# A change to a kernel

A Trainium2 kernel in Tile. Each change is traced through the code before it is run; then its result is given, and at the end why.

## The inputs

From the reference program:

~~~python
kernel_name = 'mk_sandwich_d1_jaxref_r4_adb6c4'
~~~

The reference program's inputs, by name, type and shape:

~~~text
L0_attn_hidden_states: float32 [4, 1024, 256]
L0_attn_attention_mask: float32 [4, 256]
L0_attn_rel_embeddings: float32 [128, 256]
L0_attn_Wq: float32 [256, 256]
L0_attn_bq: float32 [256]
L0_attn_Wk: float32 [256, 256]
L0_attn_bk: float32 [256]
L0_attn_Wv: float32 [256, 256]
L0_attn_bv: float32 [256]
L0_attn_Wo: float32 [256, 256]
L0_attn_bo: float32 [256]
L0_attn_ln_scale: float32 [256]
L0_attn_ln_bias: float32 [256]
L0_ffn_W1: float32 [8, 256, 1024]
L0_ffn_b1: float32 [8, 1024]
L0_ffn_W2: float32 [8, 1024, 256]
L0_ffn_b2: float32 [8, 256]
L0_ffn_Wr: float32 [256, 8]
L0_ffn_br: float32 [8]
~~~

## The kernel

This version passes the check below. Parts that the changes do not touch are left out, as marked.

~~~python
import math
from contextlib import ExitStack
import concourse.bass as bass
import concourse.tile as tile
from concourse import mybir
from concourse._compat import with_exitstack
F32 = mybir.dt.float32
AF = mybir.ActivationFunctionType
ALU = mybir.AluOpType
AX = mybir.AxisListType
PSUM = bass.MemoryType.PSUM
DRAM = bass.MemoryType.DRAM
P = 128
B, S, C = 4, 1024, 256
NH, D = 16, 16
HP = 32
NG = 4
GH = 4
NT = S // P
NTOK = B * S
SPAN = 64
E, FF = 8, 1024
NFC = FF // P
KC = C // P
W = 512
WIN = 3 * P
TW = 255
TC, TP = P, P
HI, LO = 55, 455
QB = 4
# ... lines 31 to 36 left out
SLOTS = E * NTOK + NTOK
I32 = mybir.dt.int32
SCALE = 1.0 / math.sqrt(D * 3)
# ... lines 40 to 47 left out
):
# ... lines 49 to 51 left out
    const = ctx.enter_context(tc.tile_pool(name="const", bufs=1))
    small = ctx.enter_context(tc.tile_pool(name="small", bufs=4))
    ident = const.tile([P, P], F32, name="ident")
# ... lines 55 to 57 left out
    hbm = ctx.enter_context(tc.tile_pool(name="hbm", bufs=1, space=DRAM))
    x1h = hbm.tile([NTOK + P, C], F32, name="x1h")
    x1a = hbm.tile([NTOK - S, C], F32, name="x1a")
    lists = hbm.tile([SLOTS, 1], I32, name="lists")
    b1h = hbm.tile([E, P, NFC], F32, name="b1h")
    dh = hbm.tile([E, C], F32, name="dh")
    rt = ctx.enter_context(tc.tile_pool(name="rt", bufs=1))
    def stats(agg, src):
        st = small.tile([P, 6], F32, name="st")
# ... lines 67 to 74 left out
    def normalize(dst, src, agg, rs, i):
        nc.vector.tensor_scalar(dst, src, agg[:, i, 0:1], rs[:, i : i + 1], ALU.subtract, ALU.mult)
    with ExitStack() as ax:
        wts = ax.enter_context(tc.tile_pool(name="wts", bufs=1))
        wq = wts.tile([P, KC, NG * P], F32, name="wq")
        wk = wts.tile([P, KC, NG * P], F32, name="wk")
        wv = wts.tile([P, KC, C], F32, name="wv")
        wo = wts.tile([P, KC, C], F32, name="wo")
        tab = wts.tile([P, NG, 2, TW + 1], F32, name="tab")
        bias = wts.tile([P, NG, 3], F32, name="bias")
        keep = wts.tile([P, 2], F32, name="keep")
        obb = wts.tile([P, 4, C], F32, name="obb")
        mask = wts.tile([P, 2, P], F32, name="mask")
        m4 = wts.tile([P, QB, P], F32, name="m4")
        p_u = ax.enter_context(tc.tile_pool(name="p_u", bufs=7, space=PSUM))
        p_v = ax.enter_context(tc.tile_pool(name="p_v", bufs=1, space=PSUM))
        xin = ax.enter_context(tc.tile_pool(name="xin", bufs=3))
# ... lines 92 to 104 stand in the diff
            agg = small.tile([P, NT, 2], F32, name="agg")
            for n in range(2):
                stats(agg[:, n, :], xt[:, n, :])
            begun[b, t] = xt, agg, rsqrt(agg, 2, 1e-5)
        def prep1(b, t):
            xt, agg, rs = begun[b, t]
            for n in range(2):
                normalize(xt[:, n, :], xt[:, n, :], agg, rs, n)
            begun[b, t] = xt
        def prep2(b, t):
            xt = begun.pop((b, t))
            if t == 0:
                xT[b] = xts.tile([P, KC, S], F32, name="xT")
            pm = unit()
            for n in range(2):
                for k in range(KC):
# ... lines 121 to 126 stand in the diff
            nc.sync.dma_start(out=xrh[r0 : r0 + 2 * P, :].rearrange("(t p) c -> p t c", p=P), in_=xt)
        wr = rt.tile([P, KC, E], F32, name="wr")
        brb = rt.tile([P, E], F32, name="brb")
        iota = rt.tile([P, E], F32, name="iota")
        ebase = rt.tile([P, E], F32, name="ebase")
        ones_m = rt.tile([P, P], F32, name="ones_m")
        before = rt.tile([P, P], F32, name="before")
        ids = rt.tile([P, B * NT], I32, name="ids")
        count = rt.tile([P, E], F32, name="count")
        rb = rt.tile([P, E * NFC], F32, name="rb")
        drow = rt.tile([E, C], F32, name="drow")
        dsum = rt.tile([P, C], F32, name="dsum")
        four = rt.tile([P, E], F32, name="four")
        num_e = rt.tile([P, E], F32, name="num_e")
# ... lines 141 to 161 stand in the diff
            nc.gpsimd.memset(dsum, 0.0)
            for e in range(E):
                nc.vector.tensor_reduce(four[:, e : e + 1], ident[:, e::HP], AX.X, ALU.add)
            nc.vector.tensor_scalar(num_e, iota, float(E), None, ALU.add)
# ... lines 166 to 257 stand in the diff
                        pm, lhsT=posk[:, g * P : (g + 1) * P], rhs=hot[:, n, :], start=True, stop=True
# ... lines 259 to 329 stand in the diff
            gs, ts = slice(g * P, (g + 1) * P), slice(t, t + 512)
            if (n, what) not in proj:
                for m in ("q",) if what == "q" else ("k", "k_hi"):
                    proj[n, m] = qkp.tile([P, S - 2 * P if m == "k_hi" else S], F32, name=m)
            w = wq if what == "q" else wk
            pm = unit()
            for kc in range(KC):
                nc.tensor.matmul(pm, lhsT=w[:, kc, gs], rhs=xT[b][:, kc, ts], start=(kc == 0), stop=(kc == KC - 1))
            if what == "q":
                nc.scalar.activation(proj[n, "q"][:, ts], pm, AF.Identity, bias=bias[:, g, 0:1], scale=SCALE)
            else:
                tl = min(t + 512, S - 2 * P)
                nc.scalar.activation(
                    proj[n, "k_hi"][:, t:tl], pm[:, : tl - t], AF.Identity, bias=bias[:, g, 1:2], scale=keep[:, 0:1]
                )
                nc.scalar.activation(proj[n, "k"][:, ts], pm, AF.Identity, bias=bias[:, g, 2:3], scale=keep[:, 1:2])
        vals = {}
        def values(b, t):
            if t == 0:
                vals[b] = []
                for g in range(NG):
                    v = vp.tile([P, NT, GH, VW], F32, name="v")
                    nc.gpsimd.memset(v[:, :, :, D:], 0.0)
                    nc.gpsimd.memset(v[:, :, :, D : D + 1], 1.0)
                    vals[b].append(v)
            pm = unit()
            for j in range(2):
                for kc in range(KC):
                    nc.tensor.matmul(
                        pm[:, j * C : (j + 1) * C], lhsT=xT[b][:, kc, (t + j) * P : (t + j + 1) * P],
                        rhs=wv[:, kc, :], start=(kc == 0), stop=(kc == KC - 1),
                    )
            for j in range(2):
                for g in range(NG):
                    nc.vector.tensor_tensor(
                        vals[b][g][:, t + j, :, :D],
                        pm[:, j * C + g * GH * D : j * C + (g + 1) * GH * D].rearrange("p (h e) -> p h e", e=D),
# ... lines 367 to 373 stand in the diff
            us = [unit() for _ in range(GH)]
            for m, src in enumerate(("q", "k")):
                for h in range(GH):
                    r = h * HP
                    nc.tensor.matmul(
# ... lines 379 to 399 stand in the diff
        kept, most = {}, {}
        def runs(i):
            x0 = max(i - 1, 0)
            z = min(i + 2, NT)
            xs = [(x0, z, False)]
            if x0 + 4 > NT:
                xs.insert(0, (NT - 4, x0, True))
            else:
                xs.insert(0, (z, x0 + 4, False))
            lo, hi = min(x0, NT - 4), x0 + 4
            ys = []
            if lo > 0:
                ys.append((0, lo, True))
            if hi < NT:
                ys.append((hi, NT, False))
            return xs, ys
        banks = {}
        def turn_x(u):
            n, i = divmod(u, NT)
            a, z = max(i - 1, 0), min(i + 2, NT)
            us = banks["x", u] = [unit() for _ in range(GH)]
            for h in range(GH):
                for c in range(a, z):
                    at = (i - c + 1) * P
                    nc.tensor.matmul(
                        us[h][:, (c - a) * P : (c - a + 1) * P], lhsT=near[u - i + c, 1][:, h, at : at + P], rhs=ident,
                        start=(c == a), stop=False, is_transpose=True,
                    )
        def first_x(u):
# ... lines 429 to 431 left out
            xs, _ = runs(i)
            us = banks.pop(("x", u))
            for c0, c1, small_k in xs:
                for h in range(GH):
                    r = h * HP
                    at = 0 if c0 == a else nw
# ... lines 438 to 445 left out
        def near_x(u, h0, h1):
            n, i = divmod(u, NT)
            a, z = max(i - 1, 0), min(i + 2, NT)
            nw, w0 = (z - a) * P, (a - i + 1) * P
            us, sn, mx = banks["n", u], kept[u], most[u]
            for h in range(h0, h1):
                nc.vector.tensor_tensor_reduce(
                    out=sn[:, h, w0 : w0 + nw], in0=us[h][:, :nw], in1=near[u, 0][:, h, w0 : w0 + nw],
                    scale=1.0, scalar=-3.0e38, op0=ALU.add, op1=ALU.max, accum_out=mx[:, h, 0:1],
                )
                nc.vector.tensor_reduce(mx[:, h, 1:2], us[h][:, nw:], AX.X, ALU.max)
        def first_y(u):
# ... lines 458 to 460 left out
            _, ys = runs(i)
            us = [unit() for _ in range(GH)]
            at = 0
# ... lines 464 to 488 left out
        def turn_near(blk, c):
            n, qb = divmod(blk, NQ)
            t0 = qb * QB
            us = banks["s", blk, c] = [unit() for _ in range(GH)]
            a, z = max(c - 1, t0), min(c + 2, t0 + QB)
            for h in range(GH):
                for t in range(a, z):
                    at = (c - t + 1) * P
                    nc.tensor.matmul(
                        us[h][:, (t - t0) * P : (t - t0 + 1) * P], lhsT=kept[n * NT + t][:, h, at : at + P], rhs=ident,
                        start=(t == a), stop=False, is_transpose=True,
                    )
        def second(blk, c):
# ... lines 502 to 521 left out
            pt = ptp.tile([P, GH, 512], F32, name="pt")
# ... lines 523 to 526 left out
        def attend(blk, c, pt, first, last):
# ... lines 528 to 535 left out
            sv = two.tile([P, 512], F32, name="sv")
            nc.scalar.copy(sv, pv)
            tails.append((blk, sv))
        tails = []
# ... lines 540 to 543 left out
                ctxs[b] = ctp.tile([P, NT, C], F32, name="ctx")
# ... lines 545 to 557 left out
        def others(e):
            w2 = []
            for n in range(2):
                w2.append(ctp.tile([P, NFC // 2, C], F32, name="w2", tag="o", bufs=2))
                nc.sync.dma_start(
                    out=w2[n], in_=w2_d[e, n * FF // 2 : (n + 1) * FF // 2].rearrange("(f p) c -> p f c", p=P)
                )
            lift = small.tile([P, NFC, HP], F32, name="lift", bufs=2)
            nc.vector.memset(lift, 0.0)
            nc.vector.tensor_copy(lift[:, :, :E], rb[:, e * NFC : (e + 1) * NFC].unsqueeze(2).to_broadcast([P, NFC, E]))
            nc.vector.memset(lift[:, :, e : e + 1], 0.0)
            begun[e] = w2, lift
        def others2(e):
            w2, lift = begun.pop(e)
            pm = unit()
            for f in range(NFC):
                r = f % 4 * HP
                nc.tensor.matmul(
                    pm[r : r + HP, :C], lhsT=lift[:, f, :], rhs=w2[f // 4][:, f % 4, :], start=(f < 4), stop=(f >= 4)
                )
            nc.vector.tensor_tensor(dsum, dsum, pm[:, :C], ALU.add)
            if e == E - 1:
                pm = unit()
                nc.tensor.matmul(pm[:E, :C], lhsT=four, rhs=dsum, start=True, stop=True)
                nc.vector.tensor_tensor(drow, drow, pm[:E, :C], ALU.add)
                nc.sync.dma_start(out=dh, in_=drow)
        queue, late, fetched = [], [], {}
        def fetch(b, hf, what, places=None):
            for t in range(0, NT // 2, 2):
                if (b, hf, t, what) not in fetched:
                    w = fetched[b, hf, t, what] = places.pop(0) if places else xin.tile([P, 2, C], F32, name="xt")
# ... lines 589 to 689 left out
            def place():
                pm = unit()
                pk = pm[:, : HT * E]
                nc.tensor.matmul(pk, lhsT=before, rhs=lg.rearrange("p n e -> p (n e)"), start=True, stop=False)
                nc.tensor.matmul(pk, lhsT=ones_m, rhs=acc.rearrange("p n e -> p (n e)"), start=False, stop=True)
                nc.vector.tensor_tensor(
                    acc, pk.rearrange("p (n e) -> p n e", e=E), ebase.unsqueeze(1).to_broadcast([P, HT, E]), ALU.add
                )
                nc.vector.tensor_tensor(acc, acc, lg, ALU.mult)
                sl = small.tile([P, HT], F32, name="sl")
                nc.vector.tensor_reduce(sl, acc, AX.X, ALU.add)
                si = small.tile([P, HT], I32, name="si")
                nc.vector.tensor_copy(si, sl)
                keep_["si"] = si
# ... lines 704 to 763 left out
            base = blk_p.tile([P, E], F32, name="base")
# ... lines 765 to 771 left out
        def slots(part):
            cum, base = sized[part]
            n = NBS[part]
            hot = blk_p.tile([P, n, E + 1], F32, name="hot", bufs=1)
# ... lines 776 to 778 left out
            one = blk_p.tile([P, n, E], F32, name="one", bufs=1)
            nc.vector.tensor_tensor(one, hot[:, :, :E], hot[:, :, 1:], ALU.subtract)
            at = hot[:, :, :E]
# ... lines 782 to 795 left out
        def begin(i):
            part, j = (0, i) if i < NF else (1, i - NF)
            both, res = found[part]
            at = nc.sync.value_load(res[0:1, 0, j : j + 1], min_val=0, max_val=E * NTOK)
# ... lines 800 to 802 left out
        def weights(i):
# ... lines 804 to 810 left out
            if i % 4 == 0:
                tiles = (
                    stg.tile([P, GH, 2, TW + 1], F32, name="stage").rearrange("p h m w -> p (h m w)"),
# ... lines 814 to 816 left out
                tiles = [ptp.tile([P, GH, 512], F32, name="pt").rearrange("p h q -> p (h q)") for _ in range(2)]
# ... lines 818 to 884 left out
        def close(i):
# ... lines 886 to 888 left out
            nc.vector.tensor_tensor(y, y, v["x"], ALU.add)
            nc.gpsimd.indirect_dma_start(
                out=out_r, out_offset=bass.IndirectOffsetOnAxis(ap=v["it"][:, 0:1], axis=0),
                in_=y, in_offset=None, bounds_check=NTOK - 1, oob_is_err=False,
            )
        NU = B * NG * NT
        ORDER = {0: list(range(NT)), 1: [(3 + c) % NT for c in range(NT)]}
        pend = []
        def where(blk, m):
            return blk, ORDER[blk % NQ][m]
        def keys(blk, m):
            c = ORDER[blk % NQ][m]
            pend.append((blk, c, second(blk, c), m == 0, m == NT - 1))
        def sums(keep):
            if len(pend) > keep:
                attend(*pend.pop(0))
        def extras(u):
            n, i = divmod(u, NT)
# ... lines 907 to 925 stand in the diff
        def ahead(u, f, lag):
            n, i = divmod(u, NT)
# ... lines 928 to 945 stand in the diff
                f(*args)
        def one_late():
            if late:
                f, *args = late.pop(0)
                f(*args)
        started = []
        def start(i):
            for j in range(len(started), min(i + 1, NB)):
                if j >= NF:
                    if queue or late:
                        break
                    begin(j)
                gather(j)
                started.append(j)
        def fetch_last():
            places = []
            for _ in range(2):
                w = ring.tile([P, GH, WIN], F32, name="qpos", bufs=2).rearrange("p h w -> p (h w)")
# ... lines 964 to 966 left out
        EARLY = {
            (NU - 3, 1): [(weights, 0)],
            (NU - 2, 2): [(start, 2)],
            (NU - 1, 2): [(measure, 0), (measure, 1), (center, 0)],
            (NU, 0): [(weights, 1)],
            (NU, 1): [(turn_in, 0)],
            (NU, 2): [(center, 1), (layer1, 0)],
            (NU + 1, 0): [(fetch_last,)],
            (NU + 1, 1): [(turn_in, 1), (measure, 2), (start, 4)],
            (NU + 1, 2): [(layer2, 0)],
            (NU + 2, 1): [(center, 2)],
            (NU + 2, 2): [(layer1, 1), (close, 0)],
            (NU + 3, 0): [(weights, 2)],
            (NU + 3, 1): [(turn_in, 2), (measure, 3), (start, 5)],
            (NU + 3, 2): [(layer2, 1)],
        }
        def early(u, place):
            for f, *args in EARLY.get((u, place), []):
                f(*args)
        for u in range(NU + QB):
# ... lines 987 to 1004 stand in the diff
                    near_x(u, 2, GH)
# ... lines 1006 to 1047 stand in the diff
                if one:
# ... lines 1049 to 1084 stand in the diff
            sums(0)
        divide(*tails.pop(0))
        weights(3)
        weights(4)
        for i in range(2, NB):
            if i + 1 < NB:
                center(i + 1)
            layer1(i)
            close(i - 1)
            slot()
            if i + 3 < NB:
                while len(started) <= i + 3:
                    slot()
                    if not queue:
                        one_late()
# ... lines 1100 to 1124 left out
def _constants():
# ... lines 1126 to 1132 left out
    gmask = np.zeros((P, NG), np.float32)
# ... lines 1134 to 1143 left out
def kernel(**inputs):
# ... lines 1145 to 1151 left out
    for name, a in given.items():
        arrays[f"in_{name}_dram"] = a
        args.append(nc.dram_tensor(f"in_{name}_dram", a.shape, mybir.dt.from_np(a.dtype), kind="ExternalInput").ap())
# ... lines 1155 to 1159 left out
~~~

## The check

Each version is built for the chip and then run in the instruction-level simulator with its race detector on. The run must end, and the outputs must be finite and agree with the reference within bounds. A version can fail by a data race, a semaphore race, a deadlock, NaN or inf, wrong values, a read of memory that it has not written, or a refusal by the build. The simulator fills memory that was never written with NaN and refuses most reads of bytes that still belong to an earlier tile. Tile gives a tile its slot at its first write; tiles of one tag take their slots in the order in which the code first writes them, while other ready work may be reordered; a deadlock over slots is found when the kernel is built.

## Change 1, to the kernel above

~~~diff
--- before.py
+++ after.py
@@ -92,13 +92,15 @@
         xts = ax.enter_context(tc.tile_pool(name="xts", bufs=1))
         dram = ax.enter_context(tc.tile_pool(name="dram", bufs=1, space=DRAM))
         xrh = dram.tile([NTOK, C], F32, name="xrh")
-        shifts = [[dram.tile([P, GH, W], F32, name=f"shift{n}{m}") for m in range(2)] for n in range(3)]
+        shifts = [dram.tile([P + 1, GH, 2, W], F32, name=f"shift{n}") for n in range(3)]
         def unit():
             return p_u.tile([P, 512], F32, name="u")
         xT = {}
         begun = {}
-        def load(b, t, pool=xin):
-            xt = begun[b, t] = pool.tile([P, 2, C], F32, name="xt")
+        def load(b, t, xt=None):
+            if xt is None:
+                xt = xin.tile([P, 2, C], F32, name="xt")
+            begun[b, t] = xt
             nc.sync.dma_start(out=xt, in_=x_t[b][:, t : t + 2, :])
         def prep(b, t):
             xt = begun[b, t]
@@ -121,6 +123,11 @@
                     at = (k * 2 + n) * P
                     nc.tensor.transpose(pm[:, at : at + P], xt[:, n, k * P : (k + 1) * P], ident)
             nc.scalar.copy(xT[b][:, :, t * P : (t + 2) * P], pm.rearrange("p (k t) -> p k t", k=KC))
+            begun[b, t] = xt
+            if b:
+                prep3(b, t)
+        def prep3(b, t):
+            xt = begun.pop((b, t))
             for n in range(2):
                 nc.gpsimd.tensor_tensor(xt[:, n, :], xt[:, n, :], obb[:, 0, :], ALU.add)
             r0 = (b * NT + t) * P
@@ -141,21 +148,28 @@
         steps = rt.tile([P, B * NT], F32, name="steps")
         behind_t = rt.tile([P, B * NT], F32, name="behind_t")
         ahead_t = rt.tile([P, B * NT], F32, name="ahead_t")
-        def route_setup(sp):
+        ax.enter_context(tc.manual_schedule())
+        ctp = ax.enter_context(tc.tile_pool(name="ctp", bufs=1))
+        two = ax.enter_context(tc.tile_pool(name="two", bufs=3))
+        hot = ctp.tile([P, 2, W], F32, name="hot", tag="o", bufs=2)
+        mix = ctp.tile([P, 2, NG, P], F32, name="mix", tag="o", bufs=2)
+        wT = ctp.tile([P, NG, 2, KC, P], F32, name="wT", tag="ctx")
+        posk = two.tile([P, NG * P], F32, name="posk", tag="sv")
+        relT = rt.tile([P, KC, P], F32, name="relT")
+        bk_row = two.tile([1, NH, HP], F32, name="bk_row", tag="sv")
+        x6 = two.tile([P, 2, C], F32, name="x6", tag="sv")
+        row = rt.tile([P, 5], F32, name="row")
+        far = rt.tile([P, 2, NG, 3], F32, name="far")
+        gmask = rt.tile([P, NG], F32, name="gmask")
+        rows = rt.tile([P, 3], F32, name="rows")
+        def load_routes():
             nc.sync.dma_start(out=wr, in_=wr_d.rearrange("(k p) e -> p k e", p=P))
             nc.sync.dma_start(out=brb, in_=br_d.partition_broadcast(P))
             nc.sync.dma_start(out=iota, in_=iota_d)
+        def route_setup():
             nc.vector.tensor_scalar(ebase, iota, float(E), float(NTOK), ALU.add, ALU.mult)
             nc.gpsimd.affine_select(
                 out=before, in_=ones_m, pattern=[[1, P]], compare_op=ALU.is_gt, fill=0.0, base=0, channel_multiplier=-1
-            )
-            nc.gpsimd.affine_select(
-                out=mask[:, 0, :], in_=ones_m, pattern=[[-1, P]], compare_op=ALU.is_ge, fill=0.0,
-                base=TC - P, channel_multiplier=1,
-            )
-            nc.gpsimd.affine_select(
-                out=mask[:, 1, :], in_=ones_m, pattern=[[1, P]], compare_op=ALU.is_ge, fill=0.0,
-                base=3 * P - 1 - TP - TW, channel_multiplier=-1,
             )
             nc.gpsimd.iota(ids, pattern=[[P, B * NT]], base=0, channel_multiplier=1)
             nc.gpsimd.memset(count, 0.0)
@@ -166,92 +180,83 @@
             nc.gpsimd.iota(steps, pattern=[[1, B * NT]], base=0, channel_multiplier=0, allow_small_or_imprecise_dtypes=True)
             nc.vector.tensor_scalar(behind_t, steps, float(TB), None, ALU.mult)
             nc.vector.tensor_scalar(ahead_t, behind_t, float(TB), None, ALU.add)
-            pad = sp.tile([P, SLOTS // P], I32, name="pad")
+            pad = blk_p.tile([P, SLOTS // P], I32, name="pad", bufs=1)
             nc.gpsimd.memset(pad, NTOK)
             nc.sync.dma_start(out=lists.rearrange("(p n) o -> p (n o)", p=P), in_=pad)
-        def clear(sp):
-            zero = sp.tile([P, GH, W - TW - P], F32, name="zero")
-            nc.gpsimd.memset(zero, 0.0)
-            for pair in shifts:
-                for dt, c0 in zip(pair, (TC, TP)):
-                    nc.sync.dma_start(out=dt[:, :, :c0], in_=zero[:, :, :c0])
-                    nc.sync.dma_start(out=dt[:, :, c0 + TW :], in_=zero[:, :, : W - TW - c0])
-            nc.sync.dma_start(out=x1h[NTOK:, :], in_=zero[:, :2, :P])
+        def others_tiles(sp):
+            return sp[: E * NFC, :P], sp[:E, P : P + C], sp[:, P + C : P + C + E * NFC]
+        def others_load(sp):
+            b1r, b2r, _ = others_tiles(sp)
+            nc.sync.dma_start(out=b1r, in_=b1_d.rearrange("e (f p) -> (e f) p", p=P))
+            nc.sync.dma_start(out=b2r, in_=b2_d)
         def others_setup(sp):
-            b1r = sp.tile([E * NFC, P], F32, name="b1r")
-            nc.sync.dma_start(out=b1r, in_=b1_d.rearrange("e (f p) -> (e f) p", p=P))
-            b2r = sp.tile([E, C], F32, name="b2r")
-            nc.sync.dma_start(out=b2r, in_=b2_d)
+            b1r, b2r, b1c = others_tiles(sp)
             pm = unit()
             nc.tensor.transpose(pm[:, : E * NFC], b1r, ident[: E * NFC, : E * NFC])
-            b1c = sp.tile([P, E * NFC], F32, name="b1c")
             nc.vector.tensor_copy(b1c, pm[:, : E * NFC])
-            nc.sync.dma_start(out=b1h.rearrange("e p f -> p e f"), in_=b1c.rearrange("p (e f) -> p e f", e=E))
             nc.vector.tensor_scalar(rb, b1c, 0.0, None, ALU.max)
             pm = unit()
             nc.tensor.matmul(pm[:E, :C], lhsT=ones_m[:E, :E], rhs=b2r, start=True, stop=True)
             nc.vector.tensor_copy(drow, pm[:E, :C])
+        def others_store(sp):
+            b1c = others_tiles(sp)[2]
+            nc.sync.dma_start(out=b1h.rearrange("e p f -> p e f"), in_=b1c.rearrange("p (e f) -> p e f", e=E))
         with tc.tile_pool(name="setup", bufs=1) as sp:
             relr = sp.tile([P, C], F32, name="relr")
+            raw = sp.tile([P, 2, KC, C], F32, name="raw")
+            brow = sp.tile([1, 2, C], F32, name="brow")
+            zero = sp.tile([P, W - TW], F32, name="zero")
+            bq_row = sp.tile([1, NH, HP], F32, name="bq_row")
+            bcol = rt.tile([P, 2, NG], F32, name="bcol")
             nc.sync.dma_start(out=relr, in_=rel_d)
-            raw = sp.tile([P, 2, KC, C], F32, name="raw")
             nc.sync.dma_start(out=raw[:, 1], in_=wk_d.rearrange("(k p) c -> p k c", p=P))
-            brow = sp.tile([1, 2, C], F32, name="brow")
-            for n, d in enumerate((bq_d, bk_d)):
+            for n, d in ((1, bk_d), (0, bq_d)):
                 nc.sync.dma_start(out=brow[:, n, :], in_=d.rearrange("(o c) -> o c", o=1))
-            hot = sp.tile([P, 2, W], F32, name="hot")
+            load(0, 0)
             nc.sync.dma_start(out=hot[:, 0, :], in_=hotc_d)
             nc.sync.dma_start(out=hot[:, 1, :], in_=hotp_d)
-            gmask = sp.tile([P, NG], F32, name="gmask")
             nc.sync.dma_start(out=gmask, in_=gmask_d)
             nc.sync.dma_start(out=raw[:, 0], in_=wq_d.rearrange("(k p) c -> p k c", p=P))
-            for t in range(0, NT, 2):
-                load(0, t, sp if t == 6 else xin)
-            for n, d in enumerate((bo_d, lns_d, lnb_d, bv_d)):
-                nc.sync.dma_start(out=obb[:, n, :], in_=d.partition_broadcast(P))
+            load(0, 2)
+            def clear(n):
+                nc.sync.dma_start(
+                    out=shifts[n][:P, :, :, : W - TW].rearrange("p h m w -> p (h m) w"),
+                    in_=zero.unsqueeze(1).to_broadcast([P, 2 * GH, W - TW]),
+                )
+                nc.sync.dma_start(out=shifts[n][P : P + 1, 0, 0, :1], in_=zero[:1, :1])
             nc.gpsimd.memset(ones_m, 1.0)
-            for w in (wk, wq):
-                nc.gpsimd.memset(w, 0.0)
-            nc.gpsimd.memset(m4, 0.0)
-            for n, w in ((1, wk), (0, wq)):
-                nc.vector.tensor_copy(
-                    w.rearrange("p k (h e) -> p k h e", e=HP)[:, :, :, :D],
-                    raw[:, n].rearrange("p k (h e) -> p k h e", e=D),
-                )
-            ones = ones_m[0:1, :]
-            bpad = sp.tile([1, 2, NH, HP], F32, name="bpad")
-            nc.vector.memset(bpad, 0.0)
-            for n in range(2):
-                nc.vector.tensor_copy(bpad[:, n, :, :D], brow[:, n, :].rearrange("p (h e) -> p h e", e=D))
-            bflat = bpad.rearrange("o n h e -> o n (h e)")
-            bcol = sp.tile([P, 2, NG], F32, name="bcol")
-            pm = unit()
-            for n in range(2):
-                for g in range(NG):
-                    nc.tensor.matmul(
-                        pm[:, n * NG + g : n * NG + g + 1], lhsT=bflat[:, n, g * P : (g + 1) * P],
-                        rhs=ones[:, 0:1], start=True, stop=True,
-                    )
-            nc.vector.tensor_copy(bcol.rearrange("p n g -> p (n g)"), pm[:, : 2 * NG])
-            row = sp.tile([P, 5], F32, name="row")
+            nc.gpsimd.memset(wk, 0.0)
+            nc.gpsimd.memset(zero, 0.0)
+            nc.gpsimd.memset(wq, 0.0)
+            for w in (bk_row, bq_row):
+                nc.vector.memset(w, 0.0)
             for j in range(5):
                 nc.vector.tensor_reduce(row[:, j : j + 1], ident[:, D + j :: HP], AX.X, ALU.add)
             nc.vector.tensor_scalar(keep[:, 0:1], row[:, 3:4], -1.0, 1.0, ALU.mult, ALU.add)
             nc.vector.tensor_scalar(keep[:, 1:2], row[:, 2:3], -1.0, 1.0, ALU.mult, ALU.add)
-            relT = sp.tile([P, KC, P], F32, name="relT")
-            pm = unit()
-            for k in range(KC):
-                nc.tensor.transpose(pm[:, k * P : (k + 1) * P], relr[:, k * P : (k + 1) * P], ident)
-            nc.vector.tensor_copy(relT.rearrange("p k t -> p (k t)"), pm[:, :C])
-            posk = sp.tile([P, NG * P], F32, name="posk")
-            pm = unit()
-            for k in range(KC):
-                nc.tensor.matmul(pm, lhsT=relT[:, k, :], rhs=wk[:, k, :], start=(k == 0), stop=False)
-            nc.tensor.matmul(pm, lhsT=ones, rhs=bflat[:, 1, :], start=False, stop=True)
-            nc.vector.tensor_copy(posk, pm)
-            far = sp.tile([P, 2, NG, 2], F32, name="far")
-            mix = sp.tile([P, 2, NG, P], F32, name="mix")
-            for g in range(NG):
+            nc.vector.tensor_tensor(rows[:, 0:1], row[:, 2:3], row[:, 3:4], ALU.add)
+            for j in range(2):
+                nc.vector.tensor_tensor(rows[:, 1 + j : 2 + j], row[:, j : j + 1], row[:, 4:5], ALU.add)
+            for n in range(2):
+                nc.vector.tensor_copy(mix[:, n], ident.unsqueeze(1).to_broadcast([P, NG, P]))
+            def widen(n, w):
+                nc.vector.tensor_copy(
+                    w.rearrange("p k (h e) -> p k h e", e=HP)[:, :, :, :D],
+                    raw[:, n].rearrange("p k (h e) -> p k h e", e=D),
+                )
+            def turn_w(g, n, w):
+                pm = unit()
+                for k in range(KC):
+                    nc.tensor.transpose(pm[:, k * P : (k + 1) * P], w[:, k, g * P : (g + 1) * P], ident)
+                nc.scalar.copy(wT[:, g, n].rearrange("p k c -> p (k c)"), pm[:, :C])
+            def key_pos(g0, g1):
+                pm = unit()
+                n = (g1 - g0) * P
+                for k in range(KC):
+                    nc.tensor.matmul(pm[:, :n], lhsT=relT[:, k, :], rhs=wk[:, k, g0 * P : g1 * P], start=(k == 0), stop=False)
+                nc.tensor.matmul(pm[:, :n], lhsT=ones, rhs=bflat[1][:, g0 * P : g1 * P], start=False, stop=True)
+                nc.scalar.copy(posk[:, g0 * P : g1 * P], pm[:, :n])
+            def columns(g):
                 for n, (c0, hi, lo, sc) in enumerate(((TC, HI, LO, 1.0), (TP, LO, HI, SCALE))):
                     pm = unit()
                     nc.tensor.matmul(
@@ -259,71 +264,80 @@
                     )
                     nc.vector.tensor_scalar(far[:, n, g, 0:1], pm[:, hi : hi + 1], sc, None, ALU.mult)
                     nc.vector.tensor_scalar(far[:, n, g, 1:2], pm[:, lo : lo + 1], sc, None, ALU.mult)
-                    nc.vector.tensor_scalar(
-                        tab[:, g, n, :TW], pm[:, c0 : c0 + TW], sc, far[:, n, g, 1:2], ALU.mult, ALU.subtract
-                    )
-                    nc.vector.tensor_tensor(tab[:, g, n, TW:], far[:, n, g, 0:1], far[:, n, g, 1:2], ALU.subtract)
-                    nc.vector.tensor_copy(mix[:, n, g, :], ident)
                     for j in range(2):
                         nc.vector.tensor_scalar(
                             mix[:, n, g, D + 2 * n + j :: HP], gmask, far[:, n, g, j : j + 1], None, ALU.mult
                         )
-            for t in range(0, NT, 2):
-                prep(0, t)
-                prep1(0, t)
-                prep2(0, t)
-            turned = {}
-            for n, w in enumerate((wq, wk)):
-                for g in range(NG):
-                    pm = unit()
+                    nc.vector.tensor_scalar(far[:, n, g, 2:3], pm[:, lo : lo + 1], -sc, None, ALU.mult)
+                    nc.scalar.activation(tab[:, g, n, :TW], pm[:, c0 : c0 + TW], AF.Identity, bias=far[:, n, g, 2:3], scale=sc)
+                    nc.vector.tensor_tensor(tab[:, g, n, TW:], far[:, n, g, 0:1], far[:, n, g, 1:2], ALU.subtract)
+            def bias_rows():
+                pm = unit()
+                for n in range(2):
+                    for g in range(NG):
+                        nc.tensor.matmul(
+                            pm[:, n * NG + g : n * NG + g + 1], lhsT=bflat[n][:, g * P : (g + 1) * P],
+                            rhs=ones[:, 0:1], start=True, stop=True,
+                        )
+                nc.vector.tensor_copy(bcol.rearrange("p n g -> p (n g)"), pm[:, : 2 * NG])
+            def fold(g):
+                pm = unit()
+                for n in range(2):
                     for k in range(KC):
-                        nc.tensor.transpose(pm[:, k * P : (k + 1) * P], w[:, k, g * P : (g + 1) * P], ident)
-                    wT = turned[n, g] = sp.tile([P, KC, P], F32, name="wT", bufs=2 * NG)
-                    nc.scalar.copy(wT.rearrange("p k c -> p (k c)"), pm[:, :C])
-            for n, w in enumerate((wq, wk)):
-                for g in range(NG):
-                    pm = unit()
-                    for k in range(KC):
-                        nc.tensor.matmul(
-                            pm[:, k * P : (k + 1) * P], lhsT=turned[n, g][:, k, :], rhs=mix[:, n, g, :], start=True, stop=True
-                        )
+                        at = (n * KC + k) * P
+                        nc.tensor.matmul(pm[:, at : at + P], lhsT=wT[:, g, n, k, :], rhs=mix[:, n, g, :], start=True, stop=True)
+                for n, w in enumerate((wq, wk)):
                     at = D + 2 * n
                     nc.vector.tensor_copy(
                         w[:, :, g * P : (g + 1) * P].rearrange("p k (h e) -> p k h e", e=HP)[:, :, :, at : at + 2],
-                        pm[:, :C].rearrange("p (k h e) -> p k h e", k=KC, e=HP)[:, :, :, at : at + 2],
+                        pm[:, n * C : (n + 1) * C].rearrange("p (k h e) -> p k h e", k=KC, e=HP)[:, :, :, at : at + 2],
                     )
-            pm = unit()
-            for n in range(2):
-                for g in range(NG):
-                    nc.tensor.matmul(
-                        pm[:, n * NG + g : n * NG + g + 1], lhsT=mix[:, n, g, :], rhs=bcol[:, n, g : g + 1],
-                        start=True, stop=True,
-                    )
-            for g in range(NG):
-                nc.vector.tensor_scalar(bias[:, g, 0:1], pm[:, g : g + 1], SCALE, row[:, 2:3], ALU.mult, ALU.add)
-                nc.vector.tensor_tensor(bias[:, g, 0:1], bias[:, g, 0:1], row[:, 3:4], ALU.add)
+                pm = unit()
+                for n in range(2):
+                    nc.tensor.matmul(pm[:, n : n + 1], lhsT=mix[:, n, g, :], rhs=bcol[:, n, g : g + 1], start=True, stop=True)
+                nc.vector.tensor_scalar(bias[:, g, 0:1], pm[:, 0:1], SCALE, rows[:, 0:1], ALU.mult, ALU.add)
                 for j in range(2):
                     nc.vector.tensor_scalar(
-                        bias[:, g, 1 + j : 2 + j], pm[:, NG + g : NG + g + 1], keep[:, j : j + 1], row[:, j : j + 1],
-                        ALU.mult, ALU.add,
+                        bias[:, g, 1 + j : 2 + j], pm[:, 1:2], keep[:, j : j + 1], rows[:, 1 + j : 2 + j], ALU.mult, ALU.add
                     )
-                    nc.vector.tensor_tensor(bias[:, g, 1 + j : 2 + j], bias[:, g, 1 + j : 2 + j], row[:, 4:5], ALU.add)
-            nc.sync.dma_start(out=wv, in_=wv_d.rearrange("(k p) c -> p k c", p=P))
-            route_setup(sp)
-            nc.sync.dma_start(out=wo, in_=wo_d.rearrange("(k p) c -> p k c", p=P))
-            others_setup(sp)
-            clear(sp)
-        ax.enter_context(tc.manual_schedule())
-        ctp = ax.enter_context(tc.tile_pool(name="ctp", bufs=1))
-        two = ax.enter_context(tc.tile_pool(name="two", bufs=3))
+            ones = ones_m[0:1, :]
+            bflat = [w.rearrange("o h e -> o (h e)") for w in (bq_row, bk_row)]
+            pm = unit()
+            for k in range(KC):
+                nc.tensor.transpose(pm[:, k * P : (k + 1) * P], relr[:, k * P : (k + 1) * P], ident)
+            nc.scalar.copy(relT.rearrange("p k t -> p (k t)"), pm[:, :C])
+            widen(1, wk)
+            for n, w in ((1, bk_row), (0, bq_row)):
+                nc.vector.tensor_copy(w[:, :, :D], brow[:, n, :].rearrange("p (h e) -> p h e", e=D))
+            turn_w(0, 1, wk)
+            key_pos(0, 1)
+            prep(0, 0)
+            bias_rows()
+            columns(0)
+            prep1(0, 0)
+            widen(0, wq)
+            prep(0, 2)
+            turn_w(0, 0, wq)
+            prep2(0, 0)
+            prep1(0, 2)
+            prep2(0, 2)
+            fold(0)
+            for n in range(3):
+                clear(n)
+                if n == 0:
+                    load(0, 4)
+                    load(0, 6, x6)
+                    nc.sync.dma_start(out=wv, in_=wv_d.rearrange("(k p) c -> p k c", p=P))
+                    for n_, d in ((3, bv_d), (0, bo_d)):
+                        nc.sync.dma_start(out=obb[:, n_, :], in_=d.partition_broadcast(P))
+            nc.sync.dma_start(out=x1h[NTOK:, :], in_=zero[:, :C])
         stg = ax.enter_context(tc.tile_pool(name="stg", bufs=1))
+        ptp = ax.enter_context(tc.tile_pool(name="ptp", bufs=2))
         blk_p = ax.enter_context(tc.tile_pool(name="blk", bufs=4))
         qkp = ax.enter_context(tc.tile_pool(name="qkp", bufs=2))
         vp = ax.enter_context(tc.tile_pool(name="vp", bufs=NG + 1))
         ring = ax.enter_context(tc.tile_pool(name="ring", bufs=4))
-        ptp = ax.enter_context(tc.tile_pool(name="ptp", bufs=2))
         pv = p_v.tile([P, 512], F32, name="pv")
-        nc.vector.memset(pv, 0.0)
         proj = {}
         def project(n, what, t):
             b, g = divmod(n, NG)
@@ -367,7 +381,7 @@
                         obb[:, 3, g * GH * D : (g + 1) * GH * D].rearrange("p (h e) -> p h e", e=D), ALU.add,
                     )
         near, ends = {}, {}
-        def tables(u):
+        def tables(u, place=None):
             n, i = divmod(u, NT)
             g = n % NG
             ts = slice(i * P, (i + 1) * P)
@@ -379,21 +393,37 @@
                         us[h][:, m * (TW + 1) : (m + 1) * (TW + 1)], lhsT=proj[n, src][r : r + HP, ts],
                         rhs=tab[r : r + HP, g, m, :], start=True, stop=True,
                     )
-            st = stg.tile([P, GH, 2, TW + 1], F32, name="stage")
+            if place is None:
+                place = stg.tile([P, GH, 2, TW + 1], F32, name="stage").rearrange("p h m w -> p (h m w)")
+            st = place.rearrange("p (h m w) -> p h m w", h=GH, m=2)
             for h in range(GH):
                 nc.scalar.copy(st[:, h].rearrange("p m w -> p (m w)"), us[h][:, : 2 * (TW + 1)])
-            en = small.tile([P, 2, GH], F32, name="ends")
+            en = small.tile([P, 2, GH], F32, name="ends", bufs=6)
             nc.gpsimd.tensor_copy(en, st[:, :, :, TW].rearrange("p h m -> p m h"))
             ends[u] = en
-            for m, c0 in ((1, TP), (0, TC)):
-                nc.sync.dma_start(out=shifts[u % 3][m][:, :, c0 : c0 + TW], in_=st[:, :, m, :TW])
+            for m0, m1 in ((1, 2), (0, 1)) if u < QB else ((0, 2),):
+                nc.sync.dma_start(out=shifts[u % 3][:P, :, m0:m1, W - TW :], in_=st[:, :, m0:m1, :TW])
         def skewed(u, m):
-            dt = shifts[u % 3][m]
+            dt = shifts[u % 3]
+            i = u % NT
+            c0, c1 = (P if i == 0 else 0), (2 * P if i == NT - 1 else WIN)
             near[u, m] = nr = ring.tile([P, GH, WIN], F32, name=("qpos", "kpos")[m], bufs=(2, 4)[m])
-            skew = bass.AP(tensor=dt.tensor, offset=dt.offset + P - 1, ap=[[GH * W - 1, P], [W, GH], [1, WIN]])
-            nc.sync.dma_start(out=nr, in_=skew)
+            skew = bass.AP(
+                tensor=dt.tensor, offset=dt.offset + m * W + W - TW - 1 + c0,
+                ap=[[2 * GH * W - 1, P], [2 * W, GH], [1, c1 - c0]],
+            )
+            nc.sync.dma_start(out=nr[:, :, c0:c1], in_=skew)
         def mend(u, m):
             if u % NT != (0, NT - 1)[m]:
+                if u <= QB and 0:
+                    w = near[u, m][:, :, (0, 2 * P)[m] : (P, 3 * P)[m]]
+                    t = aside[u % 2 * 2 + m]
+                    nc.gpsimd.tensor_tensor(
+                        t, mask[:, m, :].unsqueeze(1).to_broadcast([P, GH, P]),
+                        ends[u][:, m, :].unsqueeze(2).to_broadcast([P, GH, P]), ALU.mult,
+                    )
+                    nc.vector.tensor_tensor(w, w, t, ALU.add)
+                    return
                 for h in range(GH):
                     w = near[u, m][:, h, (0, 2 * P)[m] : (P, 3 * P)[m]]
                     nc.vector.scalar_tensor_tensor(w, mask[:, m, :], ends[u][:, m, h : h + 1], w, ALU.mult, ALU.add)
@@ -907,19 +937,20 @@
             b, g = divmod(n, NG)
             if u >= NU:
                 return
-            if u % 3 == 1 and u // 3 < E:
-                others(u // 3)
-            if u % 3 == 0 and 1 <= u // 3 <= E:
-                others2(u // 3 - 1)
+            setup_rest(u)
+            if u % 3 == 0 and 2 <= u // 3 < E + 2:
+                others(u // 3 - 2)
+            if u % 3 == 2 and 2 <= u // 3 < E + 2:
+                others2(u // 3 - 2)
             if g == 0 and i < 4 and b:
                 values(b, 2 * i)
             if n + 1 < NU // NT:
-                if i == 4:
+                if i == 3:
                     project(n + 1, "q", 0)
                     project(n + 1, "k", 0)
+                elif i == 4:
+                    project(n + 1, "k", 512)
                 elif i == 5:
-                    project(n + 1, "k", 512)
-                elif i == 6:
                     project(n + 1, "q", 512)
                 if g == NG - 1 and b + 1 < B and 1 <= i < 5:
                     prep2(b + 1, 2 * i - 2)
@@ -928,18 +959,70 @@
             b, g = divmod(n, NG)
             if u < NU and g == NG - 1 and b + 1 < B and 0 <= i - lag < 4:
                 f(b + 1, 2 * (i - lag))
-        for what in ("q", "k"):
-            for t in (0, 512):
-                project(0, what, t)
-        for u in range(3):
-            tables(u)
-            skewed(u, 1)
+        def mask_setup():
+            nc.gpsimd.affine_select(
+                out=mask[:, 0, :], in_=ones_m, pattern=[[-1, P]], compare_op=ALU.is_ge, fill=0.0,
+                base=TC - P, channel_multiplier=1,
+            )
+            nc.gpsimd.affine_select(
+                out=mask[:, 1, :], in_=ones_m, pattern=[[1, P]], compare_op=ALU.is_ge, fill=0.0,
+                base=3 * P - 1 - TP - TW, channel_multiplier=-1,
+            )
+            nc.gpsimd.memset(m4, 0.0)
+            nc.vector.memset(pv, 0.0)
+        def place():
+            return ptp.tile([P, GH, 512], F32, name="pt").rearrange("p h w -> p (h w)")
+        prep(0, 4)
+        prep(0, 6)
+        project(0, "q", 0)
+        project(0, "k", 0)
+        prep1(0, 4)
+        prep1(0, 6)
+        tables(0)
+        mask_setup()
+        prep2(0, 4)
+        prep2(0, 6)
+        tables(1, place())
+        skewed(0, 1)
+        project(0, "k", 512)
+        tables(2, place())
+        skewed(1, 1)
+        skewed(0, 0)
+        aside = place().rearrange("p (n h q) -> n p h q", n=4, h=GH)
+        project(0, "q", 512)
+        values(0, 0)
+        values(0, 2)
+        skewed(2, 1)
+        tables(3)
+        skewed(1, 0)
+        for t in range(0, NT, 2):
+            prep3(0, t)
+        key_pos(1, NG)
+        mend(0, 1)
+        mend(1, 1)
+        mend(0, 0)
+        misc = []
+        def setup_rest(u):
+            g = u + 1
+            if g < NG:
+                for n, w in ((1, wk), (0, wq)):
+                    turn_w(g, n, w)
+                columns(g)
             if u < 2:
-                skewed(u, 0)
-            values(0, 2 * u)
-        values(0, 6)
-        for u, m in ((0, 1), (1, 1), (0, 0)):
-            mend(u, m)
+                values(0, 4 + 2 * u)
+            elif u == 3:
+                load_routes()
+            elif u == 4:
+                misc.append(ctp.tile([P, 4, C], F32, name="misc", tag="o", bufs=2).rearrange("p n c -> p (n c)"))
+                others_load(misc[0])
+                nc.sync.dma_start(out=wo, in_=wo_d.rearrange("(k p) c -> p k c", p=P))
+                for j, d in ((1, lns_d), (2, lnb_d)):
+                    nc.sync.dma_start(out=obb[:, j, :], in_=d.partition_broadcast(P))
+            elif u == 5:
+                others_setup(misc[0])
+                others_store(misc[0])
+            elif u == 7:
+                route_setup()
         def slot():
             if queue and not (late and queue[0][0] is begin):
                 f, *args = queue.pop(0)
@@ -987,18 +1070,34 @@
             blk, s = u // QB - 1, u % QB
             one = u < NU
             two_ = blk >= 0
-            if s == 0:
-                early(u, 0)
-                slot()
-                ahead(u, load, 0)
+            if u < QB:
+                turn_x(u)
+                first_x(u)
+                near_x(u, 0, GH)
+                if u + 4 < NU:
+                    tables(u + 4)
+                if u + 3 < NU:
+                    skewed(u + 3, 1)
+                if u + 2 < NU:
+                    skewed(u + 2, 0)
+                if u:
+                    fold(u)
+                if u + 2 < NU:
+                    mend(u + 2, 1)
+                first_y(u)
+                if u + 1 < NU:
+                    mend(u + 1, 0)
+                extras(u)
+            elif s == 0:
                 if one:
                     turn_x(u)
                 if one:
                     first_x(u)
+                if one:
+                    near_x(u, 0, 2)
                 if two_:
                     pm = maxima(blk)
-                if one:
-                    near_x(u, 0, 2)
+                one_late()
                 if two_:
                     add_maxima(blk, pm)
                 if one:
@@ -1006,42 +1105,45 @@
                 sums(0)
                 if two_:
                     turn_near(*where(blk, 2 * s))
-                if tails:
-                    divide(*tails.pop(0))
-                if two_:
-                    keys(blk, 2 * s)
-                if u + 2 < NU:
-                    mend(u + 2, 1)
-                ahead(u, prep, 0)
-                slot()
-                if u + 3 < NU:
-                    tables(u + 3)
-                    skewed(u + 3, 1)
-                if 0 < u + 2 < NU:
-                    skewed(u + 2, 0)
-                sums(0)
-                slot()
-                early(u, 1)
-                if two_:
-                    turn_near(*where(blk, 2 * s + 1))
-                if two_:
-                    keys(blk, 2 * s + 1)
                 if not one:
                     slot()
                     slot()
+                if two_:
+                    keys(blk, 2 * s)
+                if tails:
+                    divide(*tails.pop(0))
+                slot()
+                ahead(u, prep1, 1)
+                ahead(u, load, 0)
+                extras(u)
+                if u + 2 < NU:
+                    mend(u + 2, 1)
+                slot()
+                if u + 4 < NU:
+                    tables(u + 4)
+                if u + 3 < NU:
+                    skewed(u + 3, 1)
+                if u + 2 < NU:
+                    skewed(u + 2, 0)
+                slot()
+                early(u, 1)
                 if u + 1 < NU:
                     mend(u + 1, 0)
-                ahead(u, prep1, 1)
+                early(u, 0)
+                if two_:
+                    turn_near(*where(blk, 2 * s + 1))
+                ahead(u, prep, 0)
+                if two_:
+                    keys(blk, 2 * s + 1)
+                sums(0)
                 if one:
                     first_y(u)
-                one_late()
                 early(u, 2)
-                extras(u)
             else:
-                early(u, 0)
-                ahead(u, load, 0)
                 if two_:
                     turn_near(*where(blk, 2 * s))
+                if tails:
+                    divide(*tails.pop(0))
                 if two_:
                     keys(blk, 2 * s)
                 slot()
@@ -1049,36 +1151,37 @@
                     turn_x(u)
                 if one:
                     first_x(u)
-                if one:
-                    near_x(u, 0, GH)
-                slot()
-                if u + 2 < NU:
-                    mend(u + 2, 1)
-                sums(0)
-                if u + 3 < NU:
-                    tables(u + 3)
-                    skewed(u + 3, 1)
-                if 0 < u + 2 < NU:
-                    skewed(u + 2, 0)
-                if u + 1 < NU:
-                    mend(u + 1, 0)
-                if tails:
-                    divide(*tails.pop(0))
-                sums(0)
+                ahead(u, load, 0)
                 early(u, 1)
-                if two_:
-                    turn_near(*where(blk, 2 * s + 1))
-                ahead(u, prep1, 1)
-                if two_:
-                    keys(blk, 2 * s + 1)
-                if one:
-                    first_y(u)
-                slot()
                 if not one:
                     slot()
                     slot()
+                if one:
+                    near_x(u, 0, GH)
+                ahead(u, prep1, 1)
+                slot()
+                sums(0)
+                if u + 4 < NU:
+                    tables(u + 4)
+                if u + 3 < NU:
+                    skewed(u + 3, 1)
+                if u + 2 < NU:
+                    skewed(u + 2, 0)
+                one_late()
+                sums(0)
+                if two_:
+                    turn_near(*where(blk, 2 * s + 1))
+                early(u, 0)
+                if two_:
+                    keys(blk, 2 * s + 1)
+                if u + 2 < NU:
+                    mend(u + 2, 1)
+                if one:
+                    first_y(u)
                 ahead(u, prep, 0)
-                one_late()
+                slot()
+                if u + 1 < NU:
+                    mend(u + 1, 0)
                 early(u, 2)
                 extras(u)
         while pend:
~~~

### Trace

1. Hunks in order.
 - `shifts`: three DRAM tiles `[P+1, GH, 2, W]` replace six `[P, GH, W]`. `load` takes a tile.
 - `prep2` is split; `prep3` does the `obb` add and the `xrh` store.
 - `manual_schedule`, `ctp` and `two` open before `setup`. `hot`, `mix` (tag "o"), `wT` (tag "ctx"), `posk`, `bk_row`, `x6` (tag "sv") borrow slots; `relT`, `far`, `rows`, `gmask` move to `rt`.
 - `pad` goes to `blk_p`; `others_*` work in slices of one `misc` tile.
 - Setup becomes `widen`, `turn_w`, `key_pos`, `columns`, `bias_rows`, `fold`; of `turn_w`, `key_pos`, `columns` and `fold`, only group 0 is done in the `setup` pool.
 - `ptp` opens earlier; the `pv` memset moves.
 - `tables` takes a place, `ends` gets bufs=6, `skewed` gets a new AP and a trimmed range, `mend` gets a dead branch.
 - `extras`: `others` starts later and the projections move one trip earlier.
 - The prologue and the main loop are reordered; `tables` leads by 4.

2. Is the new skew the same function? Old: column 127-p+j with data from 128, so data index j-p-1. New: `W - TW - 1` = 256, column 256-p+j with data from `W - TW` = 257, again j-p-1. The lowest column is 129 (p=127, j=0), which is zero. The highest is 639 (p=0, j=383), which falls at column 127 of the next 512-row, inside the zeroed 0..256. At p=127, h=3, m=1, j=383 gives 512, element `[P,0,0,0]`, written by `shifts[n][P : P + 1, 0, 0, :1]`. Every read byte has a writer.

3. Are the trimmed `c0:c1` parts read? For i=0, columns 0:128 are not loaded. `near_x` has a=0, so w0=128 and nw=256, reading 128:384. For keys at c=0, `at` is 128 or 256. For i=7, `near_x` reads 0:256, and `at` for c=7 is 0 or 128. `mend` skips m=0 at i=0 and m=1 at i=7. Closed.

4. Rotation of `shifts[u % 3]`. In trip u `tables(u + 4)` overwrites buffer (u+1)%3. Its readers `skewed(u+1, 1)` and `skewed(u+1, 0)` were written in trips u-2 and u-1. At u=0, `tables(4)` hits buffer 1, after `skewed(1, 1)` and `skewed(1, 0)` in the prologue; `tables(3)` hits buffer 0 after `skewed(0, 0)`. Fine.

5. Ring slots. `kpos` has 4: `skewed(u+3, 1)` takes the slot of u-1, whose last reader is `turn_x(u)`, earlier in all three branches. `qpos` has 2: `skewed(u+2, 0)` takes the slot of u, after `near_x(u, ...)` in all branches. `ends` has four live units against 6 slots.

6. Borrowed slots. `hot` is last read in `columns(3)` at u=2, `mix` and `wT` in `fold(3)` at u=3. `misc` is written at u=4 and last used at u=5; `others(0)` takes two "o" slots at u=6. `posk` ends at u=2, `bk_row` at `key_pos(1, NG)`, `x6` at `prep3(0, 6)`; `sv` first appears with blk 0, at u=4 or later. `bq_row`, `raw`, `zero` are not used after the `setup` pool. `aside` is never written or read, because of `and 0`.

7. Per-group setup. `key_pos(1, NG)` reads `wk` groups 1..3 before any fold of them; `fold(0)` touches only group 0. `columns(1)` runs at u=0, `fold(1)` at u=1, and `project(1, ...)` at u=3. `bias` gets row 2 plus row 3, and row j plus row 4, through `rows`, as before. `tab` is sc·pm - far, as before. Closed.

8. `others2(0)` at u=8 needs `dsum`, cleared in `route_setup` at u=7, and `rb`, from u=5. `others2(7)` is at u=29. Closed.

9. Projections against `xT`. Does every `project(n + 1, ...)` find its columns? Within one batch (g<3) `xT[b]` is complete. The crossing case is g=3, where n+1 belongs to b+1. First crossing: n=3, u=24..31, `xT[1]`.
 - `prep2(b + 1, 2 * i - 2)` runs for i=1..4: t=0 at u=25, t=2 at u=26, t=4 at u=27, t=6 at u=28. Each writes `xT[b][:, :, t * P : (t + 2) * P]`, so 768:1024 comes only at u=28.
 - i=3 (u=27): `project(4, "q", 0)` and `"k", 0` read 0:512, from t=0 and t=2. Good.
 - i=4 (u=28): `project(n + 1, "k", 512)` has ts = 512:1024 and multiplies `rhs=xT[b][:, kc, ts]`.
 - i=5: the q half, complete by then.

10. The order inside `extras` at i=4: the `elif i == 4:` arm comes first, and `if g == NG - 1 and b + 1 < B and 1 <= i < 5: prep2(...)` follows. So at u=28 the matmul reads columns 768:1024 of `xT[1]` before `prep2(1, 6)` writes them. Before the change this projection was at i=5, one trip after the last `prep2`.

11. Could another line fill those columns earlier? The other `prep2` calls are for b=0. `setup_rest(28)` does nothing. `ahead(u, prep1, 1)` at i=4 only normalizes `xt` for t=6; it does not touch `xT`. `xT[1]` was created at t=0 as a new tile of `xts` with bufs=1, so it lies over `xT[0]`. Tile makes an order only from earlier writes to later reads; the copy at t=6 becomes a write after the read. Those bytes therefore hold data of the earlier tile at the read.

12. Remaining loop. `load`, `prep`, `prep1` for b+1: `load` at i precedes `prep` at i in both late branches, and `prep1` with lag 1 precedes `prep2` in the same trip. PSUM units: `turn_x` takes 4 of 7, and they are free after `near_x`, before `turn_near` and `tables` take 4 more. No cycle shows in the printed lines. The SBUF total cannot be formed with lines left out; the growth is about 1 KiB for `relT` plus 1.1 KiB for `pad` and small columns.

13. Weighing. The skew layout, ring rotation and borrowed slots all close. The read at u=28 is certain in program order on every schedule: a quarter of `xT[1]` is read with only the earlier tile's bytes beneath. The same happens at the next batch crossings. A checker that follows tile ownership refuses it; wrong key values would be the result only if it did not. The forecast is a read of bytes that still belong to another tile.

Verdict before the run: it reads memory that it has not written, or goes out of bounds (chance of passing: 4 in 100).

### Result

The version read memory that it had not written, or went out of bounds.

~~~text
RuntimeError: Attempt to read data for sbuf tensor xT_4166 (id: 350) accessed memory that's potentially conflicting with
  - xT_253 (line 119, id: 63)
~~~

## Trying a fix

Steps 9 and 10 already found this fault. The message's `xT_4166` is the next batch's tile, `xT[1]` at u=28, and `xT_253`, made at line 119, is the earlier tile of the same `xts` slot. With the earlier projection trips kept, `prep2` must precede `project` within `extras`.

~~~diff
--- before.py
+++ after.py
@@ -946,4 +946,6 @@
                 values(b, 2 * i)
             if n + 1 < NU // NT:
+                if g == NG - 1 and b + 1 < B and 1 <= i < 5:
+                    prep2(b + 1, 2 * i - 2)
                 if i == 3:
                     project(n + 1, "q", 0)
@@ -953,6 +955,4 @@
                 elif i == 5:
                     project(n + 1, "q", 512)
-                if g == NG - 1 and b + 1 < B and 1 <= i < 5:
-                    prep2(b + 1, 2 * i - 2)
         def ahead(u, f, lag):
             n, i = divmod(u, NT)
~~~

At each batch crossing `prep2(b + 1, 6)` now writes columns 768:1024 before `project(n + 1, "k", 512)` reads them, and the earlier projection trips stay. Its `prep1` still runs before `extras` in both late branches. No tile is added; only the order of `unit()` claims changes, and each is released by its own copy. The remaining risk is a later fault that the stop at u=28 hid, mainly in the reordered `early` calls after the loop's last units. Chance of passing: 80 in 100.

The patched version passed the check.

The run confirms that the read of `xT[1]` is cured, with the earlier projection trips kept, and that no later fault stood behind it; it was not run on a chip. Two phrases of the forecast are false. Not "only the order of `unit()` claims changes": the `prep3` add and `xrh` store inside `prep2` move ahead too. Nor is each unit "released by its own copy": a k unit is read by two activations.

## Why change 1 failed

The check's statement gives the rule: the simulator refuses most reads of bytes that still belong to an earlier tile. A slot's new tile owns only what its writers have filled, so each column range that is read needs its writer first in program order. Before the change the two 512:1024 projections stood at i = 5 and 6, one and two trips after the last `prep2`; that distance hid the order of the lines inside `extras`.

A chip would be harmed too, by the code's order: the copy follows the read, so `proj[4, "k"]` columns 768:1024 would be made from `xT[0]`, finite but wrong (not run).

The trace in hindsight. The forecast was right, and steps 9 and 10 decided it. Step 1 is false where it says that `rows` moves to `rt`: `rows` is a new tile, and it is `row` that moves.

Step 12 is false where it says the units are free "before `turn_near` and `tables` take 4 more". In the `else` branch `turn_near(*where(blk, 2 * s))` is written before `turn_x(u)`; only the second `turn_near` and `tables` follow `near_x`. That step's "No cycle" also leans on left-out bodies (`second`, `first_x`). The patched version keeps that loop order, and its pass settles the space and deadlock doubts that step 12 leaves open.

Step 11 is false in saying that Tile makes an order "only" from earlier writes to later reads: it also orders a write after an earlier read, and that holds the copy for t = 6 behind the matmuls.

To carry over. When a change moves a consumer to an earlier trip of a hand-ordered loop, list the producer's trip for each column range at the batch crossing, and inside a shared trip check which of the two is written first.
